# A change to a kernel

A Trainium2 kernel in raw Bass. Each change is traced through the code before it is run; then its result is given, and at the end why.

## The inputs

From the reference program:

~~~python
kernel_name = 'mk_flamingo_gated_d4_seqx_r8_1a2d3a'
~~~

The reference program's inputs, by name, type and shape:

~~~text
x: float32 [128, 64, 128]
ctx_768: float32 [128, 64, 96]
mask_BxS2_bk0: bool [128, 64]
mask_BxS2_bf1: bool [128, 64]
g_xattn: float32 [4]
g_ffn: float32 [4]
L0_xattn_W_q: float32 [128, 512]
L0_xattn_W_k: float32 [96, 512]
L0_xattn_W_v: float32 [96, 512]
L0_xattn_W_o: float32 [512, 128]
L0_xattn_b_o: float32 [128]
L0_ffn_sim_matrix: float32 [128, 16]
L0_ffn_gates: float32 [16]
L0_ffn_q_proj: float32 [16, 128, 64]
L0_ffn_k_proj: float32 [16, 128, 64]
L0_ffn_v_proj: float32 [16, 128, 64]
L0_ffn_o_proj: float32 [16, 64, 128]
L1_xattn_Wq: float32 [128, 512]
L1_xattn_Wk: float32 [96, 512]
L1_xattn_Wv: float32 [96, 512]
L1_xattn_Wo: float32 [512, 128]
L1_xattn_bo: float32 [128]
L1_ffn_w_freq_real: float32 [128, 128]
L1_ffn_w_freq_imag: float32 [128, 128]
L1_ffn_bias: float32 [128]
L2_xattn_Wq: float32 [128, 128]
L2_xattn_bq: float32 [128]
L2_xattn_Wk: float32 [96, 128]
L2_xattn_bk: float32 [128]
L2_xattn_Wv: float32 [96, 128]
L2_xattn_bv: float32 [128]
L2_xattn_Wo: float32 [128, 128]
L2_xattn_bo: float32 [128]
L2_ffn_gate_w: float32 [32, 128]
L2_ffn_gate_bias: float32 [32]
L2_ffn_expert_gate: float32 [32, 64, 128]
L2_ffn_expert_up: float32 [32, 64, 128]
L2_ffn_expert_down: float32 [32, 128, 64]
L2_ffn_shared_gate: float32 [128, 128]
L2_ffn_shared_up: float32 [128, 128]
L2_ffn_shared_down: float32 [128, 128]
L3_xattn_g_norm: float32 [128]
L3_xattn_null_kv: float32 [2, 64]
L3_xattn_Wq: float32 [128, 1024]
L3_xattn_Wkv: float32 [96, 2048]
L3_xattn_Wout: float32 [1024, 128]
L3_xattn_g_out: float32 [128]
L3_ffn_U1: float32 [128, 32]
L3_ffn_V1: float32 [32, 512]
L3_ffn_b1: float32 [512]
L3_ffn_U2: float32 [512, 32]
L3_ffn_V2: float32 [32, 128]
L3_ffn_b2: float32 [128]
~~~

## The kernel

This version passes the check below. Parts that the changes do not touch are left out, as marked.

~~~python
import concourse.bass as bass
from concourse import mybir
from contextlib import ExitStack
import numpy as np
FP = mybir.dt.float32
FR = mybir.dt.float32r
U8 = mybir.dt.uint8
ALU = mybir.AluOpType
ACT = mybir.ActivationFunctionType
AX = mybir.AxisListType
P = 128
S = 64
D = 128
DC = 96
TG = 4
GT = TG * P
HP = 8
DH = 64
NE0 = 16
QKV = 3 * DH
# ... lines 21 to 29 left out
class Chip:
    def __init__(self, nc, ctx):
        self.nc, self.ctx, self.own, self.w = nc, ctx, [], {}
    def sbuf(self, name, shape, dt=FP):
        return self.ctx.enter_context(self.nc.sbuf_tensor(name, shape, dt))
# ... lines 35 to 38 left out
    def open_work(self, n, parts=0):
        self.scope = ExitStack()
        self.opened += 1
        self.work = self.scope.enter_context(self.nc.sbuf_tensor(f"work{self.opened}", [P, n], FP))
        if parts:
            self.parts = self.scope.enter_context(self.nc.sbuf_tensor(f"parts{self.opened}", [P, parts], FR))
# ... lines 45 to 60 left out
def setup(c, d):
    nc = c.nc
    V, A, T, G = nc.vector, nc.scalar, nc.tensor, nc.gpsimd
    names = []
    def res(name, shape, dt=FP):
        t = c.sbuf(name, shape, dt)
        c.w[name] = t
        return t
# ... lines 69 to 71 left out
    res("tg", [P, 8])
    early = c.early = res("early", [P, 8 * 4 * D + NE0 * QKV + NE0 * DH // P * D])
    at = [0]
    def place(name, shape, parts=P):
        n = int(np.prod(shape))
        t = early[0:parts, at[0]:at[0] + n]
        c.w[name] = t if len(shape) == 1 else t.rearrange("p (a b) -> p a b", b=shape[-1])
        at[0] += n
    for n in ("l0", "l1"):
        place(n + "_wqT", [4, D]), place(n + "_wkT", [4, DC]), place(n + "_wvT", [4, DC]), place(n + "_wo", [4, D])
# ... lines 82 to 84 left out
    res("l3_wqT", [P, 8, D])
    res("l3_wkT", [P, 8, DC])
    res("l3_wvT", [P, 8, DC])
    res("l3_wo", [P, 8, D])
    res("l2_wq", [P, D]), res("l2_wk", [DC, D]), res("l2_wv", [DC, D]), res("l2_wo", [P, D])
# ... lines 90 to 93 left out
    res("l2_bcol", [P, 2])
    res("rows", [P, 7, D])
    res("hm", [P, 16])
    res("nksel", [P, 2])
    res("nvsel", [P, 8, 2, 16])
    res("nvcol", [P, 1])
    res("gnrow", [P, D])
# ... lines 101 to 106 stand in the diff
    res("eps", [P, TG])
    res("half", [P, 16])
    res("l0f_sim", [P, NE0])
    res("l0f_sig", [P, NE0])
    res("causal", [P, P])
    res("iota16", [P, NE0])
    res("l2f_wr", [P, NE2])
    res("l2f_bias", [P, NE2])
    res("tri4", [P, 4, 4])
    c.open_work(26 * 1024)
# ... lines 117 to 127 left out
    loads_small, loads_x, loads_big = [], [], []
    loads_small += [(c.w["ident"][:, :], d["ident"]), (c.w["tg"][:, :], d["gates"]), (c.w["rows"][:, :, :], d["rows"]),
                    (c.w["hm"][:, :], d["hm"]), (c.w["nksel"][:, :], d["nksel"]), (c.w["nvsel"][:, :, :, :], d["nvsel"]),
                    (c.w["nvcol"][:, :], d["nvcol"]), (c.w["gnrow"][:, :], d["gnrow"]), (c.w["l2_bcol"][:, :], d["l2_bcol"]),
                    (c.w["l3f_b1"][:, :], d["l3f_b1"]),
                    (dftc, d["dftc"]), (dfts, d["dfts"]), (wr, d["wr"]), (wi, d["wi"]),
                    (u1t, d["u1t"]), (v1, d["v1"]), (u2t, d["u2t"]), (v2, d["v2"]),
                    (c.w["l0f_sim"][:, :], d["sim"]), (c.w["l0f_sig"][:, :], d["gates0"]),
                    (c.w["causal"][:, :], d["causal"]), (c.w["iota16"][:, :], d["iota16"]),
                    (c.w["l2f_wr"][:, :], d["l2f_wr"]), (c.w["l2f_bias"][:, :], d["l2f_bias"]), (c.w["tri4"][:, :, :], d["tri4"]),
# ... lines 138 to 143 stand in the diff
    ld_small, ld_x, ld_big = c.sem("ld_small"), c.sem("ld_x"), c.sem("ld_big")
    xv = d["x"].rearrange("(n p) c -> p n c", p=P)
    consts, chain, pe, evac, ppow, vchain = (c.sem("su_" + n) for n in ("consts", "act", "pe", "evac", "pow", "dve"))
    with nc.Block() as block:
        @block.sync
        def _(sp):
            for dst, src in loads_small:
                sp.dma_start(dst, src).then_inc(ld_small, 16)
            sp.wait_ge(ld_small, 16 * len(loads_small))
            sp.wait_ge(ld_x, 16)
            sp.wait_ge(ld_big, 16 * len(loads_big))
        @block.scalar
        def _(act):
            act.dma_start(c.w["x"][:, :, :], xv).then_inc(ld_x, 16)
            for dst, src in loads_big:
                act.dma_start(dst, src).then_inc(ld_big, 16)
            act.wait_ge(ld_small, 16 * len(loads_small))
            A.activation(c.w["tg"][:, :], c.w["tg"][:, :], ACT.Tanh).then_inc(chain, 1)
            A.activation(c.w["l0f_sig"][:, :], c.w["l0f_sig"][:, :], ACT.Exp, scale=-1.0).then_inc(chain, 1)
        @block.gpsimd
        def _(pool):
            G.memset(ones, 1.0).then_inc(consts, 1)
            G.memset(c.w["half"][:, :], -0.5).then_inc(consts, 1)
            G.memset(c.zero[:, :], 0.0)
            G.memset(c.w["eps"][:, :], LN_EPS)
            pool.wait_ge(consts, 2)
            pool.wait_ge(vchain, 2)
            G.tensor_tensor(simn2, simn2, c.w["half"][:, :], ALU.pow).then_inc(ppow, 1)
# ... lines 172 to 228 left out
class Norm:
    def __init__(self, c, name, hn, bias_row=None, twice=False):
# ... lines 231 to 233 left out
        self.moments, self.rstd_ready, self.eps_added, self.biased, self.ready, self.bn = (
            c.sem(f"{name}_{n}") for n in ("moments", "rstd", "eps", "biased", "hn", "bn"))
# ... lines 236 to 241 left out
    def take_moments(self, ve, g, r=0):
        c, V = self.c, self.c.nc.vector
        e = g * self.n + r
        if r:
            ve.wait_ge(self.mid, g + 1)
        for t in range(TG):
            src = c.w["x"][:, bass.ds(g * TG + t, 1), :] if r == 0 else self.hn[:, t, :]
            last = V.bn_stats(c.st[:, t, :], src[:, 0, :] if r == 0 else src)
        last.then_inc(self.bn, 1)
        ve.wait_ge(self.bn, e + 1)
        V.memset(c.pause[:, 0:1], 0.0)
        for t in range(TG):
            last = V.bn_aggr(c.mv[:, t, :], c.st[:, t, :])
        last.then_inc(self.moments, 1)
    def scale(self, ve, g, r=0):
        c, V = self.c, self.c.nc.vector
        e = g * self.n + r
        ve.wait_ge(self.rstd_ready, e + 1)
        for t in range(TG):
            src = c.w["x"][:, bass.ds(g * TG + t, 1), :][:, 0, :] if r == 0 else self.hn[:, t, :]
            last = V.tensor_scalar(self.hn[:, t, :], src, c.mv[:, t, 0:1], c.rstd[:, t:t + 1],
                                   ALU.subtract, ALU.mult)
        last.then_inc(self.mid if self.twice and r == 0 else self.ready, 1)
    def rstd(self, pool, g, r=0):
        c, G = self.c, self.c.nc.gpsimd
        e = g * self.n + r
        pool.wait_ge(self.moments, e + 1)
        G.tensor_tensor(c.rstd[:, 0:TG], c.mv[:, :, 1], c.w["eps"][:, 0:TG], ALU.add).then_inc(self.eps_added, 1)
        pool.wait_ge(self.eps_added, e + 1)
        G.tensor_tensor(c.rstd[:, 0:TG], c.rstd[:, 0:TG], c.w["half"][:, 0:TG], ALU.pow).then_inc(self.rstd_ready, 1)
    def bias(self, pool, g):
        c, G = self.c, self.c.nc.gpsimd
        pool.wait_ge(self.ready, g + 1)
        G.tensor_tensor(self.xg(g), self.xg(g), bc(c.w["rows"][:, self.bias_row, :], 1, TG), ALU.add).then_inc(self.biased, 1)
# ... lines 276 to 286 left out
    T = c.nc.tensor
    T.matmul(out, lh, rh, start=True, stop=False)
    T.matmul(out, lh, rl, start=False, stop=False)
    return T.matmul(out, ll, rh, start=False, stop=True)
class Unit:
    def __init__(self, it, u, passes):
        self.it, self.u, self.passes = it, u, passes
# ... lines 294 to 296 left out
    def next(self):
        return Unit(self.it + 1, 0, self.passes) if self.u else Unit(self.it, 1, self.passes)
def attention(c, d, layer):
    nc = c.nc
    V, A, T, G = nc.vector, nc.scalar, nc.tensor, nc.gpsimd
    narrow = layer == 2
    null = layer == 3
    masked = layer in (0, 3)
    passes = 2 if layer >= 2 else 1
    units = c.ngroup * passes
    pre = f"a{layer}_"
    scale = 8 ** -0.5 if narrow else DH ** -0.5
# ... lines 309 to 336 left out
    bank = {"A": c.ps[:, 0, :], "B": c.ps[:, 1, :]}
    ps_s = c.ps[:, 2, :].rearrange("p (h k) -> p h k", k=S)
    ps_t = c.ps[:, 4:6, :].rearrange("p a (h k) -> p (a h) k", k=P)
    parts = 1 if narrow else 2
    ps_o = c.ps[:, 6, :].rearrange("p (j q) -> p j q", q=P)
    acc = c.ps[:, 7, :].rearrange("p (t c) -> p t c", c=D)
    norm = Norm(c, pre + "ln", hn, bias_row, twice=null)
# ... lines 344 to 346 left out
    full = {"A": sem("fullA"), "B": sem("fullB")}
    done = {"A": sem("doneA"), "B": sem("doneB")}
# ... lines 349 to 351 left out
    nm_ready = sem("nm") if masked else None
# ... lines 353 to 376 left out
    first = [("T", 0), ("q", 0), ("k", 0), ("v", 0), ("v", 1)] if narrow else sum(steps_of(0), [])
# ... lines 378 to 384 left out
        return un.next().next() if narrow and job[0] in "Tqk" else un.next()
# ... lines 386 to 429 left out
        return next(i for kind, _, _, i in rows[s][0] if kind == "T")
    def te_scores(te, n, un, t):
# ... lines 432 to 435 left out
        for j in range(1 if narrow else HP // 2):
            for b in range(2):
                half, s = slice(b * S, b * S + S), 2 * t + b
# ... lines 439 to 453 left out
    def two_on(un, t):
        return (un, t + 2) if t < 2 else (un.next(), t - 2)
# ... lines 456 to 463 left out
    def act_turned(act, un, t):
        act.wait_ge(ot_ready, un.g * TG + t + 1)
        A.activation(oT[:, 0, :], c.ps[:, 3, 0:P], ACT.Copy).then_inc(ot_out, 1)
    def te_step(te, it, un, t, last_pair):
        rows = table_last if last_pair else table
        n = it * 8 + (4 * un.u + t)
        end = last_pair and un.u == 1
        def scores_ahead():
            if t < 2 or not end:
                if t == 2:
                    te_wait_unit(te, it, un.next(), 4 * un.u + 1)
# ... lines 475 to 477 left out
        te.wait_ge(pt_out, n * parts + 1)
# ... lines 479 to 501 left out
        te.wait_ge(pt_out, n * parts + parts + 1)
        te.wait_ge(o_out, n + 1)
        if narrow:
            for b in range(2):
                half = slice(b * S, b * S + S)
# ... lines 507 to 509 left out
        else:
            for h in range(HP):
                half = slice(DH * (h % 2), DH * (h % 2) + DH)
# ... lines 513 to 585 left out
    def mask_keys(eng, pair, un, quarters, back=False):
# ... lines 587 to 596 left out
    def copy_q(act, pair):
        s, v, _ = taken("q", pair)
        act.wait_ge(s, v)
        A.activation(qT[1], qT[0], ACT.Copy).then_inc(q_copied, 1)
    def act_exp(act, n, t):
# ... lines 602 to 604 left out
        A.activation(pr[t % 2], sc, ACT.Exp, scale=1.0 if masked else scale).then_inc(exp_ready, 1)
    def ve_max(ve, n, un, t):
# ... lines 607 to 615 left out
        elif narrow:
            V.tensor_scalar(sc, ps_s, CLAMP / scale, -CLAMP / scale, ALU.min, ALU.max).then_inc(s_out, 1)
# ... lines 618 to 627 left out
        V.tensor_tensor(sc, src, bc(mx, 2, S), ALU.subtract).then_inc(sub_ready, 1)
    def ve_probs(ve, n, un, t, it=None):
# ... lines 630 to 643 left out
        for b in range(2):
            half = slice(b * S, b * S + S)
# ... lines 646 to 657 left out
    def ve_mask(ve, un):
        tiles = mask[:, bass.ds(un.g * TG, TG), :]
        V.tensor_scalar(nm[un.u], tiles, 1.0, -NEG, ALU.subtract, ALU.mult).then_inc(nm_ready, 1)
# ... lines 661 to 665 left out
    with nc.Block() as block:
        @block.sync
        def _(sp):
            def load(un):
                src = d["ctxT"][:, bass.ds(un.g * GT, GT)]
                if not narrow:
                    sp.dma_start(ctx[un.u][0:DC, :], src).then_inc(ctx_in[un.u], 16)
                    return
                for e in range(loads):
                    sp.dma_start(ctx[un.u][0:DC, :, e, :], src.rearrange("c (s k) -> c s k", k=S)).then_inc(ctx_in[un.u], 16)
            def vdone(it, row):
                jobs = (table_first if it is None else table)[row][0]
                kind, j, b, i = [job for job in jobs if job[0] == "v"][-1]
                sp.wait_ge(full[b], before(b, i, it) + 1)
            if layer == 0:
                sp.dma_start(mask[:, :, :], d["mask0"]).then_inc(mask_in, 16)
            elif layer == 3:
                sp.dma_start(mask[:, :, :], d["mask1"]).then_inc(mask_in, 16)
            if layer == 2:
                for dst, src in ((c.w["l2f_g"], d["l2f_g"]), (c.w["l2f_u"], d["l2f_u"]), (c.w["l2f_d"], d["l2f_d"])):
                    sp.dma_start(dst, src).then_inc(c.l2f_in, 16)
# ... lines 687 to 697 left out
        def _(pool):
# ... lines 699 to 701 left out
            def body(it, last_pair):
# ... lines 703 to 707 left out
                if null:
                    pool.wait_ge(fin_mv, it + 1)
                    G.tensor_tensor(c.rstd[:, TG:2 * TG], c.mv[:, :, 1], c.w["eps"][:, 0:TG], ALU.add).then_inc(fin_eps, 1)
                    pool.wait_ge(fin_eps, it + 1)
                    G.tensor_tensor(c.rstd[:, TG:2 * TG], c.rstd[:, TG:2 * TG], c.w["half"][:, 0:TG], ALU.pow)\
# ... lines 713 to 728 left out
        def _(act):
# ... lines 730 to 746 left out
            def body(it, last_pair):
                rows = table_last if last_pair else table
                for u in range(2):
                    for t in range(TG):
                        un, n = Unit(it, u, passes), it * 8 + (4 * u + t)
                        more = t < 2 or not (last_pair and u)
                        for a in range(parts):
                            act.wait_ge(pt_ready, n * parts + a + 1)
                            A.activation(ptT[:, 4 * a:4 * a + 4, :], ps_t[:, 4 * a:4 * a + 4, :], ACT.Copy).then_inc(pt_out, 1)
# ... lines 756 to 759 left out
                        if not narrow:
                            act.wait_ge(o_ready, n + 1)
                            A.activation(oT, ps_o, ACT.Copy).then_inc(o_out, 1)
# ... lines 763 to 778 left out
        def _(ve):
# ... lines 780 to 799 left out
            def body(it, last_pair):
                rows = table_last if last_pair else table
                for u in range(2):
                    for t in range(TG):
                        un, n = Unit(it, u, passes), it * 8 + (4 * u + t)
                        end = last_pair and u == 1
# ... lines 806 to 874 left out
def wide_attention(c, d, layer):
    nc = c.nc
    V, A, T, G = nc.vector, nc.scalar, nc.tensor, nc.gpsimd
    null = layer == 3
    masked = layer in (0, 3)
    passes = 2 if null else 1
    units = c.ngroup * passes
    NJ = HP // 2
    SW = S + 1 if null else S
    pre = f"a{layer}_"
    scale = DH ** -0.5
# ... lines 886 to 889 left out
    cs = w([GT])
# ... lines 891 to 899 left out
    ch, cl = [r([GT]) for _ in range(2)], [r([GT]) for _ in range(2)]
    vh, vl = [r([TG, 3, S]) for _ in range(2)], [r([TG, 3, S]) for _ in range(2)]
    ah, al, wh, wl = (r([passes, 2, NJ, D]) for _ in range(4))
# ... lines 903 to 912 left out
    norm = Norm(c, pre + "ln", hn, bias_row, twice=null)
    sem = lambda n: c.sem(pre + n)
    mask_in, cs_in, spread_ready = sem("mask_in"), sem("cs_in"), sem("spread")
    fold_ready, fold_out, fold_low = (sem(n) for n in ("fold", "fold_out", "fold_low"))
    ht_full, ht_out, high, low = (sem(n) for n in ("ht_full", "ht_out", "high", "low"))
# ... lines 918 to 922 left out
    z_ready, s0_ready, null_max, r0_ready, r_ready, r0t_ready, acc_out = (
# ... lines 924 to 926 left out
    def heads_of(un, t):
        return (un.next(), (4 + 2 * t, 5 + 2 * t)) if t < 2 else (un.next().next(), (2 * t - 4, 2 * t - 3))
    def has_heads(u, t, last):
        return not last or (u == 0 and t < 2)
    def two_on(un, t):
        return (un, t + 2) if t < 2 else (un.next(), t - 2)
    def one_on(un, t):
        return (un, t + 1) if t < TG - 1 else (un.next(), 0)
# ... lines 935 to 937 left out
        return t == 1 and u == passes - 1 and not last if passes == 2 else t == 1 and not (last and u == 1)
    first = Unit(0, 0, passes)
    with nc.Block() as block:
        @block.sync
        def _(sp):
            def load(dst, s, un):
# ... lines 944 to 953 stand in the diff
                    un = Unit(it, u, passes)
                    if not (u == 1 and isinstance(it, int) and it == units // 2 - 2):
                        sp.wait_ge(low, un.k + 3)
                        load(cs, cs_in, un.next().next().next())
            n = units // 2
            body(0, False)
            if n > 3:
                with sp.Fori(1, n - 2) as it:
                    body(it, False)
# ... lines 963 to 973 stand in the diff
                st = src[un.u][0:DC, :].bitcast(FP).rearrange("c (t b k) -> c t b k", b=2, k=S)
                zero = c.zero[0:DC, :].rearrange("c (t b k) -> c t b k", b=2, k=S)
                G.tensor_tensor(dst[un.u][0:DC, :, 0:2, :], st, zero, ALU.add)
                G.tensor_tensor(dst[un.u][0:DC, :, 2, :], st[:, :, 0, :], zero[:, :, 0, :], ALU.add).then_inc(spread_ready, 1)
            def scale_probs(n, un, t):
                pool.wait_ge(rec_ready, n + 1)
                if null:
                    if t == 0 and un.p == 0:
                        need(pool, r_ready, un.g)
                    G.tensor_tensor(r0[:, t, un.p * HP:(un.p + 1) * HP], pr[t % 2][:, :, S], rec[t % 2], ALU.mult).then_inc(r0_ready, 1)
                G.tensor_tensor(pn[t % 2], pr[t % 2][:, :, 0:S], bc(rec[t % 2], 2, S), ALU.mult).then_inc(p_ready, 1)
            def both_halves(g):
                pool.wait_ge(acc_out, g + 1)
                G.tensor_tensor(y, y, y2, ALU.add).then_inc(fin_sum, 1)
            def finish(g):
                pool.wait_ge(fin_mv, g + 1)
                G.tensor_tensor(frstd, fmv[:, :, 1], c.w["eps"][:, 0:TG], ALU.add).then_inc(fin_eps, 1)
                pool.wait_ge(fin_eps, g + 1)
                G.tensor_tensor(frstd, frstd, c.w["half"][:, 0:TG], ALU.pow).then_inc(fin_rstd, 1)
            def add(g):
                xg = norm.xg(g)
                pool.wait_ge(fin_y, g + 1)
# ... lines 996 to 1011 stand in the diff
                        un, n = Unit(it, u, passes), it * 8 + (4 * u + t)
                        end = last and u == 1
                        if not (end and t == TG - 1):
                            scale_probs(n + 1, *one_on(un, t))
                        if t == 1 and not last:
                            pool.wait_ge(s_ready, n + 1)
                            split(un.next().next())
                        if t == 3 and not last:
                            pool.wait_ge(v_full[1], n + 1)
                            spread(un.next().next(), 0), spread(un.next().next(), 1)
                        if null:
# ... lines 1023 to 1029 left out
                            if not last and u == 0 and t >= 2:
                                norm.rstd(pool, it + 1, t - 2)
                        elif not last:
                            if t == 0:
                                norm.rstd(pool, un.k + 2)
                            if t == 2:
                                norm.bias(pool, un.k + 2)
# ... lines 1037 to 1040 left out
        def _(te):
            def turn(g):
                te.wait_ge(norm.ready, g + 1)
                for t in range(TG):
                    last = T.transpose(ps_t[:, t, :], hn[:, t, :], c.w["ident"][:, :])
                last.then_inc(ht_full, 1)
            def null_scores(g, n):
                te.wait_ge(ht_out, g + 1)
                need(te, sub_ready, n)
                for t in range(TG):
                    for b in range(2):
                        half, cols = slice(b * S, b * S + S), slice(t * P + b * S, t * P + b * S + S)
                        last = T.matmul(c.ps[half, 3, t * 2 * HP:(t + 1) * 2 * HP], hT[:, cols], pairs_of(c.w["l3_wnull"][:, :], b),
                                        start=True, stop=True)
                last.then_inc(z_ready, 1)
            def key_job(un, h):
                e, j = h % 2, h // 2
                need(te, k_done[e], un.k * 4 + j)
                lhs = [a[0:DC, un.p, e, j, :] for a in (ah, al)]
                product3(c, ps_k[e], lhs, (ch[un.u][0:DC, :], cl[un.u][0:DC, :])).then_inc(k_full[e], 1)
            def value_jobs(n, un, t):
                if t == 0:
                    te.wait_ge(spread_ready, un.k * 2 + 2)
                for e in range(2):
                    need(te, v_done[e], n)
                    lhs = [v[un.u][0:DC, t, e:e + 2, :].rearrange("c b k -> c (b k)") for v in (vh, vl)]
                    rhs = [v[0:DC, un.p, e, :, :].rearrange("p j c -> p (j c)") for v in (wh, wl)]
                    product3(c, ps_v[e], lhs, rhs).then_inc(v_full[e], 1)
# ... lines 1069 to 1073 left out
                    last = T.matmul(ps_s[b * S:b * S + S, :, :], hT[:, cols], keys, start=True, stop=True)
                last.then_inc(s_ready, 1)
            i = 0
            for p in range(passes):
                for lhs, rhs in ((wkT, wqT), (wvT, wo)):
                    need(te, fold_out, i - 1)
                    need(te, fold_low, i - 1)
                    for j in range(NJ):
                        for e in range(2):
                            half = slice(e * DH, e * DH + DH)
                            last = T.matmul(c.ps[0:DC, 2 * (i % 2) + e, j * D:(j + 1) * D], lhs[half, p * NJ + j, :], rhs[half, p * NJ + j, :],
# ... lines 1085 to 1108 stand in the diff
                        step(it, u, t, last)
            def step(it, u, t, last):
                un, n, s = Unit(it, u, passes), it * 8 + (4 * u + t), 4 * u + t
                end = last and u == 1
                te.wait_ge(p_ready, n + 1)
                need(te, pt_out, n)
                if t == 2 and not end:
                    te.wait_ge(ht_out, un.next().g + 1)
                if null and t == 0 and u == 0:
                    need(te, r0t_ready, un.g)
                for j in range(NJ):
                    tr = T.transpose(ps_t[:, j, :], pn[t % 2][:, 2 * j:2 * j + 2, :], c.w["ident"][:, :])
                tr.then_inc(pt_ready, 1)
                if t < 2 or not end:
                    if t == 2:
                        for e in range(2):
                            te.wait_ge(k_done[e], un.k * 4 + 8)
                        if null and un.p == 1:
                            te.wait_ge(s0_ready, un.g + 2)
                    scores(n + 2, *two_on(un, t))
# ... lines 1129 to 1140 left out
                for j in range(NJ):
                    for b in range(2):
                        for p in range(2):
                            half, rows = slice(b * S, b * S + S), slice(p * S, p * S + S)
# ... lines 1145 to 1147 left out
                if null and group_end:
                    te.wait_ge(r0t_ready, un.g + 1)
                    for tt in range(TG):
                        for b in range(2):
                            half, cols = slice(b * S, b * S + S), slice(tt * P + b * S, tt * P + b * S + S)
# ... lines 1153 to 1156 left out
                if turns(u, t, last):
                    turn(un.g + 1)
                if not (end and t == TG - 1):
                    value_jobs(n + 1, *one_on(un, t))
                if has_heads(u, t, last):
                    target, hs = heads_of(un, t)
                    if t == 2:
                        te.wait_ge(low, target.k + 1)
                    for h in hs:
                        key_job(target, h)
                if null and turns(u, t, last):
                    null_scores(un.g + 1, n + 3)
            by_twos(te, units // 2, body)
        @block.scalar
        def _(act):
            def take_key(un, h):
                act.wait_ge(k_full[h % 2], un.k * 4 + h // 2 + 1)
                A.activation(kp[un.u][:, h, :], ps_k[h % 2], ACT.Copy).then_inc(k_done[h % 2], 1)
            def take_values(n, t):
                for e in range(2):
                    act.wait_ge(v_full[e], n + 1)
                    A.activation(vp[t % 2][:, e, :, :].rearrange("p j c -> p (j c)"), ps_v[e], ACT.Copy).then_inc(v_done[e], 1)
            def take_hT(g):
                act.wait_ge(ht_full, g + 1)
                A.activation(hT, c.ps[:, 4, :], ACT.Copy).then_inc(ht_out, 1)
            def take_null(g):
                act.wait_ge(z_ready, g + 1)
                A.activation(s0.rearrange("p t h -> p (t h)"), c.ps[:, 3, 0:TG * 2 * HP], ACT.Copy, scale=scale).then_inc(s0_ready, 1)
# ... lines 1185 to 1190 stand in the diff
                    act.wait_ge(fold_ready, i + 1)
                    for e in range(2):
# ... lines 1193 to 1205 stand in the diff
            def left_over(it, u, t, last):
                un = Unit(it, u, passes)
                if t == 0 and u == 0:
                    return [(un.next(), 2), (un.next(), 3)] if not (isinstance(it, int) and it == 0) else []
                if t == 0:
                    return [(un.next(), 2), (un.next(), 3)] if not last else []
# ... lines 1212 to 1215 left out
            def body(it, last):
                for u in range(2):
                    for t in range(TG):
                        un, n = Unit(it, u, passes), it * 8 + (4 * u + t)
                        end = last and u == 1
                        act.wait_ge(pt_ready, n + 1)
                        A.activation(ptT[t % 2].rearrange("p j q -> p (j q)"), c.ps[:, 4, :], ACT.Copy).then_inc(pt_out, 1)
                        for target, h in left_over(it, u, t, last):
                            take_key(target, h)
                        if null and t == TG - 1 and u == 1:
                            act.wait_ge(r_ready, un.g + 1)
                            A.activation(r0T[0:2 * HP, :], c.ps[0:2 * HP, 4, :], ACT.Copy).then_inc(r0t_ready, 1)
                        if turns(u, t, last):
                            take_hT(un.g + 1)
                        if null and t == TG - 1 and u == 1:
                            act.wait_ge(acc_ready, un.g + 1)
                            need(act, added, un.g)
                            for dst, half in ((y, 6), (y2, 7)):
# ... lines 1234 to 1247 left out
        def _(ve):
            def mask_rows(un):
                tiles = mask[:, bass.ds(un.g * TG, TG), :]
                V.tensor_scalar(nm[un.u], tiles, 1.0, -NEG, ALU.subtract, ALU.mult).then_inc(nm_ready, 1)
            def shift(n, un, t):
                if masked and t == 0:
                    ve.wait_ge(nm_ready, un.k + 1)
                ve.wait_ge(s_ready, n + 1)
                need(ve, exp_ready, n - 1)
                if masked:
                    V.scalar_tensor_tensor(out=ps_s, in0=ps_s, scalar=scale, in1=bc(nm[un.u][:, t, :], 1, HP),
                                           op0=ALU.mult, op1=ALU.add).then_inc(s_read, 1)
                    ve.wait_ge(s_read, n + 1)
                V.tensor_reduce(mx[t % 2], ps_s, AX.X, ALU.max).then_inc(max_ready, 1)
                ve.wait_ge(max_ready, n + 1)
                if null:
                    logits = s0[:, t, un.p * HP:(un.p + 1) * HP]
                    ve.wait_ge(s0_ready, un.g + 1)
                    V.tensor_tensor(mx[t % 2], mx[t % 2], logits, ALU.max).then_inc(null_max, 1)
                    ve.wait_ge(null_max, n + 1)
                    V.tensor_tensor(sc[t % 2][:, :, S], logits, mx[t % 2], ALU.subtract)
                V.tensor_tensor(sc[t % 2][:, :, 0:S], ps_s, bc(mx[t % 2], 2, S), ALU.subtract).then_inc(sub_ready, 1)
            def sums(n, t):
                ve.wait_ge(exp_ready, n + 1)
                need(ve, p_ready, n - 1)
                V.tensor_reduce(den[t % 2], pr[t % 2], AX.X, ALU.add).then_inc(sum_ready, 1)
                ve.wait_ge(sum_ready, n + 1)
                V.reciprocal(rec[t % 2], den[t % 2]).then_inc(rec_ready, 1)
            def add(un):
# ... lines 1277 to 1279 left out
                V.scalar_tensor_tensor(out=xg, in0=acc[0], scalar=c.w["tg"][:, layer:layer + 1], in1=xg,
                                       op0=ALU.mult, op1=ALU.add).then_inc(half_added, 1)
                ve.wait_ge(half_added, un.g + 1)
                V.scalar_tensor_tensor(out=xg, in0=acc[1], scalar=c.w["tg"][:, layer:layer + 1], in1=xg,
# ... lines 1284 to 1290 left out
                V.memset(c.pause[:, 0:1], 0.0)
                for t in range(TG):
                    last = V.bn_aggr(fmv[:, t, :], fst[:, t, :])
                last.then_inc(fin_mv, 1)
            def finish_scale(g):
                ve.wait_ge(fin_rstd, g + 1)
# ... lines 1297 to 1323 stand in the diff
                        un, n = Unit(it, u, passes), it * 8 + (4 * u + t)
# ... lines 1325 to 1330 stand in the diff
                                finish_moments(it - 1)
                            if prior and u == 0 and t == 2:
                                finish_scale(it - 1)
                            if not last and u == 0 and t == 2:
                                norm.take_moments(ve, it + 1)
                            if not last and u == 0 and t == 3:
                                norm.scale(ve, it + 1)
                                norm.take_moments(ve, it + 1, 1)
                            if not last and u == 1 and t == 0:
                                norm.scale(ve, it + 1, 1)
                        elif not last:
                            if t == 0:
                                norm.take_moments(ve, un.k + 2)
# ... lines 1344 to 1353 stand in the diff
            if null:
                finish_moments(c.ngroup - 1), finish_scale(c.ngroup - 1)
def by_pairs(eng, n, body):
    if n > 2:
        with eng.Fori(0, n // 2 - 1) as it:
            body(it * 2, 0, False)
# ... lines 1360 to 1362 left out
def dense(c, d, layer):
    nc = c.nc
    V, A, T, G = nc.vector, nc.scalar, nc.tensor, nc.gpsimd
    pre = f"f{layer}_"
    hidden = layer == 3
    n, gate = c.ngroup, 4 + layer
    w = c.carve()
    hn = w([TG, P])
    hT = [w([GT]), w([GT])]
    hid = [w([4, GT]), w([4, GT])] if hidden else None
    ps_t, acc = c.ps[:, 0, :], [c.ps[:, 1, :], c.ps[:, 2, :]]
    ps_h = [c.ps[:, 4 + j, :] for j in range(4)]
    norm = Norm(c, pre + "ln", hn, {1: 2, 3: 4}[layer])
# ... lines 1376 to 1378 left out
    with nc.Block() as block:
        if hidden:
            @block.sync
            def _(sp):
                out = d["out"].rearrange("(n p) c -> p n c", p=P)
                def send(g):
                    sp.wait_ge(added, g + 2)
                    sp.dma_start(out[:, bass.ds(g * TG, TG), :], norm.xg(g)).then_inc(stored, 16)
                with sp.Fori(0, n) as g:
                    send(g)
                sp.wait_ge(stored, 16 * n)
# ... lines 1390 to 1394 left out
        def _(te):
# ... lines 1396 to 1410 left out
            def body(g, u, last_pair):
                te.wait_ge(added, g + 1)
                for j in range(4 if hidden else 1):
# ... lines 1414 to 1419 left out
                    for t in range(TG):
                        lhs = (hid[u][:, j, :] if hidden else hT[u])[:, t * P:(t + 1) * P]
# ... lines 1422 to 1428 left out
        def _(act):
            def take_hT(g, u):
                act.wait_ge(t_ready, g + 1)
                A.activation(hT[u], ps_t, ACT.Copy).then_inc(t_out, 1)
            def gelu(g, u, j):
                act.wait_ge(h_ready, g * 4 + j + 1)
                A.activation(hid[u][:, j, :], ps_h[j], ACT.Gelu_apprx_tanh, bias=c.w["l3f_b1"][:, j:j + 1]).then_inc(h_out, 1)
# ... lines 1436 to 1462 left out
def experts(c, d):
    nc = c.nc
    V, A, T, G = nc.vector, nc.scalar, nc.tensor, nc.gpsimd
# ... lines 1466 to 1484 left out
    norm = Norm(c, "f2_ln", hn)
# ... lines 1486 to 1490 left out
    high_ready, low_ready, w_high, w_low = sem("high"), sem("low"), sem("w_high"), sem("w_low")
    def ahead(g, u, s):
        return (g, u, s + 2) if s + 2 < NS else (g + 1, 1 - u, s + 2 - NS)
    with nc.Block() as block:
# ... lines 1495 to 1499 left out
        def _(te):
# ... lines 1501 to 1512 left out
            def gate_up(g, u, s):
# ... lines 1514 to 1520 left out
                lhs = hTh[u][:, rows], hTl[u][:, rows]
                product3(c, ps_g[s % 2][:, 0:width], lhs, (wgh[:, cols], wgl[:, cols]))
                product3(c, ps_u[s % 2][:, 0:width], lhs, (wuh[:, cols], wul[:, cols])).then_inc(gu_ready, 1)
# ... lines 1524 to 1527 left out
            def body(g, u, last_pair):
                end = last_pair and u == 1
# ... lines 1530 to 1550 left out
        def _(act):
            def take_hT(g, u):
                act.wait_ge(x_ready, g * 2 + 1)
                A.activation(hT[u], ps_x, ACT.Copy).then_inc(x_out, 1)
# ... lines 1555 to 1558 left out
            def sigmoid_exp(g):
                act.wait_ge(x_ready, g * 2 + 2)
                A.activation(den.rearrange("p t e -> p (t e)"), ps_x[:, 0:TG * NE2], ACT.Exp, scale=-1.0).then_inc(x_out, 1)
            act.sem_inc(added, 1)
            take_hT(0, 0), sigmoid_exp(0), silu(0, 0), silu(0, 1)
            def body(g, u, last_pair):
                end = last_pair and u == 1
                for s in range(NS):
                    width = blocks[s % NB][1]
                    act.wait_ge(at_ready, g * NS + s + 1)
                    A.activation(aT[s % 2][:, 0:width // P, :].rearrange("p j q -> p (j q)"), ps_a[s % 2][:, 0:width],
                                 ACT.Copy).then_inc(at_out, 1)
# ... lines 1571 to 1579 left out
        def _(ve):
# ... lines 1581 to 1583 left out
            def mults(g, u, s):
# ... lines 1585 to 1588 left out
                first = V.tensor_tensor(out, sg[s % 2][:, 0:width], ps_u[s % 2][:, 0:width], ALU.mult)
                first.then_inc(u_read, 1)
# ... lines 1591 to 1599 left out
            def routing(g, u, part):
                ch = lambda i, ins: chained(g, i, ins)
# ... lines 1602 to 1661 left out
            def split(g, u):
                ve.wait_ge(x_out, g * 2 + 1)
                split_high(c, hTh[u], hT[u]).then_inc(high_ready, 1)
                ve.wait_ge(high_ready, g + 1)
                split_low(c, hTl[u], hT[u], hTh[u]).then_inc(low_ready, 1)
# ... lines 1667 to 1678 left out
            def body(g, u, last_pair):
                end = last_pair and u == 1
# ... lines 1681 to 1695 left out
def gated_attention(c, d):
    nc = c.nc
    V, A, T, G = nc.vector, nc.scalar, nc.tensor, nc.gpsimd
# ... lines 1699 to 1705 left out
    wh, wl = r([NE0 * QKV]), r([NE0 * QKV])
# ... lines 1707 to 1713 left out
    lg, gated, active, l2, key, first, fb = (w([TG, NE0]) for _ in range(7))
# ... lines 1715 to 1717 left out
    norm = Norm(c, "f0_ln", hn)
# ... lines 1719 to 1727 left out
    high_ready, low_ready, w_high, w_low = sem("high"), sem("low"), sem("w_high"), sem("w_low")
    gexp, first_read = sem("gexp"), sem("first")
# ... lines 1730 to 1733 left out
    with nc.Block() as block:
        @block.gpsimd
        def _(pool):
            def row_norms(g):
                pool.wait_ge(n2_ready, g * TG + TG)
                G.tensor_tensor(rn_wait, c.zero[:, 0:TG], c.zero[:, 0:TG], ALU.add)
                G.tensor_scalar(rn, n2, 1e-24, None, ALU.max).then_inc(rn_ready, 1)
                pool.wait_ge(rn_ready, g * 2 + 1)
                G.tensor_tensor(rn, rn, c.w["half"][:, 0:TG], ALU.pow).then_inc(rn_ready, 1)
# ... lines 1743 to 1748 left out
        def _(te):
# ... lines 1750 to 1760 left out
            def project(g, u, t, j):
# ... lines 1762 to 1769 left out
                product3(c, ps_z[j % 4], (hTh[u][:, rows], hTl[u][:, rows]), (wh[:, cols], wl[:, cols])).then_inc(z_ready, 1)
# ... lines 1771 to 1795 left out
            def body(g, u, last_pair):
                last = last_pair and u == 1
                for t in range(TG):
                    end = last and t == TG - 1
# ... lines 1800 to 1838 left out
        def _(act):
            def take_hT(g, u):
                act.wait_ge(m_ready, g + 1)
                A.activation(hT[u], ps_m, ACT.Copy).then_inc(m_out, 1)
# ... lines 1843 to 1849 left out
            def take_mixed(m):
                for q in range(2):
                    act.wait_ge(mt_ready, m * 2 + q + 2)
                    A.activation(mT[:, 4 * q:4 * q + 4, :].rearrange("p j q -> p (j q)"), ps_m, ACT.Copy).then_inc(mt_out, 1)
# ... lines 1854 to 1857 left out
            def first_sums(g, u, t):
# ... lines 1859 to 1862 left out
                for e in range(2):
                    A.activation(part_sum[t % 2][e], ps_z[0][:, e * QKV:(e + 1) * QKV], ACT.Copy,
                                 scale=rw[u][:, t, e:e + 1]).then_inc(first_read, 1)
            take_hT(0, 0), squares(0), gate_exp(0), first_sums(0, 0, 0)
            def body(g, u, last_pair):
                for t in range(TG):
# ... lines 1869 to 1872 left out
                    A.activation(qkT, ps_x[:, 0:2 * P], ACT.Copy).then_inc(qkt_out, 1)
# ... lines 1874 to 1876 left out
                    A.activation(ex, sm, ACT.Exp, bias=nmx[:, 0:1], accum_out=esum[:, 0:1]).then_inc(exp_ready, 1)
                    act.wait_ge(pt_ready, m + 1)
                    A.activation(pT, ps_x[:, 3 * P:4 * P], ACT.Copy).then_inc(pt_out, 1)
# ... lines 1880 to 1889 left out
        def _(ve):
            def routing(g, u, part):
# ... lines 1892 to 1894 left out
                if part == 0:
# ... lines 1896 to 1900 left out
                    V.tensor_tensor(lg, lg, bc(c.w["l0f_sig"][:, :], 1, TG), ALU.subtract).then_inc(link, 1)
# ... lines 1902 to 1912 left out
                elif part == 3:
# ... lines 1914 to 1916 left out
                    V.tensor_tensor(first, key, bc(km, 2, NE0), ALU.is_equal).then_inc(link, 1)
                elif part == 4:
                    after(6)
                    V.scalar_tensor_tensor(out=l2, in0=first, scalar=-1e30, in1=lg, op0=ALU.mult, op1=ALU.add).then_inc(link, 1)
# ... lines 1921 to 1933 left out
                elif part == 7:
                    after(12)
                    V.tensor_tensor(fb, fb, first, ALU.add).then_inc(link, 1)
# ... lines 1937 to 1939 left out
                elif part == 8:
                    after(14)
                    V.tensor_tensor(active, active, fb, ALU.add)
                    V.tensor_tensor(gated, gated, bc(m1, 2, NE0), ALU.subtract).then_inc(link, 1)
# ... lines 1944 to 1971 left out
            def split(g, u):
                ve.wait_ge(m_out, g + 1)
                split_high(c, hTh[u], hT[u]).then_inc(high_ready, 1)
                ve.wait_ge(high_ready, g + 1)
                split_low(c, hTl[u], hT[u], hTh[u]).then_inc(low_ready, 1)
            norm.vector(ve, 0)
            split_high(c, wh, c.w["l0f_w"]).then_inc(w_high, 1)
            ve.wait_ge(w_high, 1)
            split_low(c, wl, c.w["l0f_w"], wh).then_inc(w_low, 1)
# ... lines 1981 to 1986 left out
            def body(g, u, last_pair):
                more = not (last_pair and u == 1)
                for t in range(TG):
                    end = not more and t == TG - 1
                    m = g * TG + t
                    z = nxt(g, u, t)
                    def sums(*js):
                        if not end:
                            for j in js:
                                add_up(*z, j)
# ... lines 1997 to 2028 left out
                    if t == 3 and not last_pair:
                        ve.wait_ge(n2_ready, g * TG + 2 * TG)
                        norm.scale(ve, g + 2)
# ... lines 2032 to 2041 left out
def program(nc, d, layers=range(8)):
    ctx = ExitStack()
    with ctx:
# ... lines 2045 to 2047 left out
        c.ps = ctx.enter_context(nc.psum_tensor("ps", [P, 8, 512], FP))
        c.st = c.sbuf("st", [P, TG, 6])
        c.mv = c.sbuf("mv", [P, TG, 2])
        c.rstd = c.sbuf("rstd", [P, 2 * TG])
        c.zero = c.sbuf("zero", [P, 512])
        c.mask = c.sbuf("mask", [P, c.ntile, S], U8)
        c.pause = c.sbuf("pause", [1, 2])
        c.l2f_in = c.sem("l2f_in")
        c.own, c.opened = [], 0
        setup(c, d)
# ... lines 2058 to 2064 stand in the diff
                attention(c, d, layer // 2)
            elif layer == 1:
                gated_attention(c, d)
            elif layer in (3, 7):
                dense(c, d, layer // 2)
            elif layer == 5:
                experts(c, d)
# ... lines 2072 to 2077 left out
def store(c, d):
    out = c.sem("out")
    with c.nc.Block() as block:
        @block.sync
        def _(sp):
            sp.dma_start(d["out"].rearrange("(n p) c -> p n c", p=P), c.w["x"][:, :, :]).then_inc(out, 16)
            sp.wait_ge(out, 16)
def layouts(i):
# ... lines 2086 to 2090 left out
    a["ctxT"] = ca(i["ctx_768"].reshape(nb * S, DC).T)
# ... lines 2092 to 2145 left out
~~~

## The check

Each version is built for the chip and then run in the instruction-level simulator with its race detector on. The run must end, and the outputs must be finite and agree with the reference within bounds. A version can fail by a data race, a semaphore race, a deadlock, NaN or inf, wrong values, a read of memory that it has not written, or a refusal by the build. The simulator fills memory that was never written with NaN and refuses most reads of bytes that still belong to an earlier tile. The race detector takes semaphore waits and drains, with what follows from them, as order. Queue order serves between TensorE's matmuls and transposes, except in the row-tile case below; on another engine it does not order a compute instruction's write after an earlier compute instruction's read, whatever the distance. It also counts as data races, when nothing orders them, two engines on one PSUM bank and 32-partition quadrant, reads included; two matmuls from different row tiles of one tiling mode into one bank and quadrant; and two Pool instructions in which different Q7 cores both read or both write the same 16 partitions, the cores being counted from each operand's start partition. A wait on an engine's compute instruction covers its earlier compute instructions. Most reads of SBUF or PSUM bytes last written under another tensor's name are refused, padding included.

## Change 1, to the kernel above

~~~diff
--- before.py
+++ after.py
@@ -101,6 +101,7 @@
     res("l3_wnull", [P, 16])
     res("l3_nwo", [16, 2, D])
     res("l1f_g", [P, D])
+    c.ctx01 = res("ctx01", [P, 2, GT])
     res("l3f_w1", [P, 512])
     res("l3f_w2", [P, 4, D])
     res("l3f_b1", [P, 4])
@@ -138,6 +139,7 @@
                     (c.w["l3_wqT"], d["l3_wqT"]), (c.w["l3_wo"], d["l3_wo"])]
     for n in ("l0_wqT", "l0_wkT", "l0_wvT", "l0_wo"):
         loads_big.append((c.w[n], d[n]))
+    loads_big.append((c.ctx01[0:DC, :, :].rearrange("p a b -> p (a b)"), d["ctxT"][:, 0:2 * GT]))
     loads_big += [(c.w["l0f_w"], d["l0f_w"]), (c.w["l0f_o"], d["l0f_o"])]
     for n in ("l1_wqT", "l1_wkT", "l1_wvT", "l1_wo", "l2_wq", "l2_wk", "l2_wv", "l2_wo", "l3_wkT", "l3_wvT"):
         loads_big.append((c.w[n], d[n]))
@@ -944,10 +946,6 @@
                 sp.dma_start(dst[0:DC, :], d["ctxT"][:, bass.ds(un.g * GT, GT)]).then_inc(s, 16)
             if masked:
                 sp.dma_start(mask[:, :, :], d["mask0" if layer == 0 else "mask1"]).then_inc(mask_in, 16)
-            load(cs, cs_in, first)
-            sp.wait_ge(low, 1)
-            load(cs, cs_in, first.next())
-            sp.wait_ge(low, 2)
             load(cs, cs_in, first.next().next())
             def body(it, last):
                 for u in range(2):
@@ -963,11 +961,12 @@
             body(n - 2, False)
         @block.gpsimd
         def _(pool):
-            def split(un):
-                pool.wait_ge(cs_in, (un.k + 1) * 16)
-                G.tensor_tensor(ch[un.u][0:DC, :], cs[0:DC, :], c.zero[0:DC, 0:GT], ALU.add).then_inc(high, 1)
+            def split(un, raw=cs):
+                if raw is cs:
+                    pool.wait_ge(cs_in, (un.k - 1) * 16)
+                G.tensor_tensor(ch[un.u][0:DC, :], raw[0:DC, :], c.zero[0:DC, 0:GT], ALU.add).then_inc(high, 1)
                 pool.wait_ge(high, un.k + 1)
-                G.tensor_tensor(cl[un.u][0:DC, :], cs[0:DC, :], ch[un.u][0:DC, :].bitcast(FP), ALU.subtract).then_inc(low, 1)
+                G.tensor_tensor(cl[un.u][0:DC, :], raw[0:DC, :], ch[un.u][0:DC, :].bitcast(FP), ALU.subtract).then_inc(low, 1)
             def spread(un, part):
                 pool.wait_ge((high, low)[part], un.k + 1)
                 src, dst = ((ch, vh), (cl, vl))[part]
@@ -996,16 +995,16 @@
                 G.tensor_tensor(y, y, bc(c.w["rows"][:, 5, :], 1, TG), ALU.mult).then_inc(fin_yg, 1)
                 pool.wait_ge(fin_yg, g + 1)
                 G.tensor_tensor(xg, xg, y, ALU.add).then_inc(added, 1)
-            split(first)
-            norm.rstd(pool, 0)
+            for r in range(norm.n):
+                norm.rstd(pool, 0, r)
             spread(first, 0), spread(first, 1)
-            split(first.next())
-            if null:
-                norm.rstd(pool, 0, 1)
-            else:
-                norm.bias(pool, 0), norm.rstd(pool, 1), norm.bias(pool, 1)
+            split(first.next(), c.ctx01[:, 0 if null else 1, :])
+            if not null:
+                norm.rstd(pool, 1), norm.bias(pool, 0)
+            spread(first.next(), 0), spread(first.next(), 1)
             scale_probs(0, first, 0)
-            spread(first.next(), 0), spread(first.next(), 1)
+            if not null:
+                norm.bias(pool, 1)
             def body(it, last):
                 for u in range(2):
                     for t in range(TG):
@@ -1085,24 +1084,25 @@
                                             start=True, stop=True)
                     last.then_inc(fold_ready, 1)
                     i += 1
-            turn(0)
             te.wait_ge(low, 1)
-            te.wait_ge(fold_out, 2 * passes)
-            te.wait_ge(fold_low, 2 * passes)
+            te.wait_ge(fold_low, 1)
             for h in range(HP):
+                if h == 4 and not null:
+                    turn(0)
                 key_job(first, h)
+            if null:
+                turn(0), null_scores(0, 0)
+                te.wait_ge(s0_ready, 1)
             te.wait_ge(ht_out, 1)
-            if null:
-                null_scores(0, 0)
-                te.wait_ge(s0_ready, 1)
             for e in range(2):
                 te.wait_ge(k_done[e], 4)
             scores(0, first, 0)
+            te.wait_ge(fold_low, 2 * passes)
             value_jobs(0, first, 0)
             te.wait_ge(low, 2)
-            for h in range(4):
-                key_job(first.next(), h)
+            key_job(first.next(), 0), key_job(first.next(), 1)
             scores(1, first, 1)
+            key_job(first.next(), 2), key_job(first.next(), 3)
             def body(it, last):
                 for u in range(2):
                     for t in range(TG):
@@ -1185,6 +1185,7 @@
             def probs(n, t):
                 act.wait_ge(sub_ready, n + 1)
                 A.activation(pr[t % 2], sc[t % 2], ACT.Exp, scale=1.0 if masked else scale).then_inc(exp_ready, 1)
+            A.activation(ch[0][0:DC, :], c.ctx01[0:DC, 0, :], ACT.Copy).then_inc(high, 1)
             i = 0
             for p in range(passes):
                 for dst in (ah, wh):
@@ -1193,13 +1194,14 @@
                         last = A.activation(dst[0:DC, p, e, :, :].rearrange("p j c -> p (j c)"), c.ps[0:DC, 2 * (i % 2) + e, :], ACT.Copy)
                     last.then_inc(fold_out, 1)
                     i += 1
-            take_hT(0)
             for h in range(HP):
+                if h == 4 and not null:
+                    take_hT(0)
                 take_key(first, h)
             if null:
-                take_null(0)
+                take_hT(0), take_null(0)
+            take_values(0, 0)
             probs(0, 0)
-            take_values(0, 0)
             for h in range(4):
                 take_key(first.next(), h)
             probs(1, 1)
@@ -1297,27 +1299,32 @@
                 for t in range(TG):
                     last = V.tensor_scalar(y[:, t, :], y[:, t, :], fmv[:, t, 0:1], frstd[:, t:t + 1], ALU.subtract, ALU.mult)
                 last.then_inc(fin_y, 1)
-            norm.take_moments(ve, 0), norm.scale(ve, 0)
+            def fold_rest(i, high_part, low_part):
+                ve.wait_ge(fold_out, i + 1)
+                for e in range(2):
+                    last = V.tensor_tensor(low_part[0:DC, i // 2, e, :, :].rearrange("p j c -> p (j c)"), c.ps[0:DC, 2 * (i % 2) + e, :],
+                                           high_part[0:DC, i // 2, e, :, :].rearrange("p j c -> p (j c)").bitcast(FP), ALU.subtract)
+                last.then_inc(fold_low, 1)
+            norm.take_moments(ve, 0)
+            ve.wait_ge(high, 1)
+            V.tensor_tensor(cl[0][0:DC, :], c.ctx01[0:DC, 0, :], ch[0][0:DC, :].bitcast(FP), ALU.subtract).then_inc(low, 1)
+            fold_rest(0, ah, al)
+            norm.scale(ve, 0)
             if null:
-                norm.take_moments(ve, 0, 1), norm.scale(ve, 0, 1)
-            i = 0
-            for p in range(passes):
-                for high_part, low_part in ((ah, al), (wh, wl)):
-                    ve.wait_ge(fold_out, i + 1)
-                    for e in range(2):
-                        last = V.tensor_tensor(low_part[0:DC, p, e, :, :].rearrange("p j c -> p (j c)"), c.ps[0:DC, 2 * (i % 2) + e, :],
-                                               high_part[0:DC, p, e, :, :].rearrange("p j c -> p (j c)").bitcast(FP), ALU.subtract)
-                    last.then_inc(fold_low, 1)
-                    i += 1
+                norm.take_moments(ve, 0, 1)
+            fold_rest(1, wh, wl)
+            if null:
+                norm.scale(ve, 0, 1)
+                fold_rest(2, ah, al), fold_rest(3, wh, wl)
             if masked:
                 ve.wait_ge(mask_in, 16)
                 mask_rows(first)
             if not null:
                 norm.take_moments(ve, 1)
+            shift(0, first, 0), sums(0, 0), shift(1, first, 1)
+            if not null:
                 ve.wait_ge(ht_full, 1)
                 norm.scale(ve, 1)
-            shift(0, first, 0), shift(1, first, 1)
-            sums(0, 0)
             def body(it, last):
                 for u in range(2):
                     for t in range(TG):
@@ -1325,6 +1332,10 @@
                         end = last and u == 1
                         if not (end and t == TG - 1):
                             sums(n + 1, t + 1)
+                        if t < 2 or not end:
+                            if t == 2 and masked:
+                                mask_rows(un.next())
+                            shift(n + 2, *two_on(un, t))
                         if null:
                             prior = not (isinstance(it, int) and it == 0)
                             if prior and u == 0 and t == 1:
@@ -1344,10 +1355,6 @@
                             if t == 2:
                                 ve.wait_ge(ht_full, un.k + 2)
                                 norm.scale(ve, un.k + 2)
-                        if t < 2 or not end:
-                            if t == 2 and masked:
-                                mask_rows(un.next())
-                            shift(n + 2, *two_on(un, t))
                         if not null and t == TG - 1:
                             add(un)
             by_twos(ve, units // 2, body)
@@ -2058,7 +2065,7 @@
         c.close_work()
         for layer in layers:
             parts = {0: 4 * GT + 12 * P * 2 + 32 * D, 1: 4 * GT + 2 * NE0 * QKV, 2: 4 * GT + 12 * P * 2 + 32 * D, 5: 4 * GT + 4 * W2N, 6: 4 * GT + 12 * P * 2 + 64 * D}
-            c.open_work({0: 18 * 1024, 2: 18 * 1024, 6: 13 * 1024, 1: 12 * 1024, 5: 12 * 1024}.get(layer, 26 * 1024), parts.get(layer, 0))
+            c.open_work({0: 17 * 1024, 2: 17 * 1024, 6: 13 * 1024, 1: 12 * 1024, 5: 12 * 1024}.get(layer, 26 * 1024), parts.get(layer, 0))
             if layer in (0, 2, 6):
                 wide_attention(c, d, layer // 2)
             elif layer == 4:
~~~

### Trace

1. Hunks in order.
   - `setup`: new SBUF tensor `ctx01` [P, 2, GT] (4096 B per partition), plus one `loads_big` entry that fills partitions 0:96 with the first 1024 columns of `ctxT`.
   - sync: the loads of `cs` for units 0 and 1 go, with `low >= 1` and `low >= 2`.
   - Pool: `split` takes `raw` and its wait becomes `(un.k - 1) * 16`. The prologue drops `split(first)` and is reordered.
   - TensorE: `turn(0)` moves. The waits `fold_out >= 2*passes` and `fold_low >= 2*passes` before the key jobs become `fold_low >= 1`, and `fold_low >= 2*passes` now stands before `value_jobs(0)`.
   - ScalarE: writes `ch[0]` (`high`), reorders `take_hT`, `take_null`, `take_values`.
   - VectorE: writes `cl[0]` (`low`). The fold remainders are interleaved with the norm, and `shift` moves ahead of the norm work in the body.
   - `program`: work for layers 0 and 2 shrinks from 18K to 17K floats.

2. Space. Parts for layers 0 and 2: 2048 + 3072 + 4096 = 9216 floats. Work plus parts before: 18432 + 9216 = 27648 floats = 110592 B. After: 17408 + 9216 = 26624 floats = 106496 B. Layer 6 holds 13312 + 2048 + 3072 + 8192 = 26624 floats, and dense layers and setup 26624. Of the sizes that can be formed, the peak falls by 4096 B, which is what `ctx01` adds. Whether the carve of layers 0 and 2 fits in 17408 floats lies partly in lines left out. A tally of the named tiles (two key buffers 8192, values 2048, score/probability buffers at most 4096, `hn`, `hT`, `cs`, `nm` 2048) is at most near 16.4K, so no overflow shows.

3. `ctx01` written before read? `loads_big.append((c.ctx01[0:DC, :, :]..., d["ctxT"][:, 0:2 * GT]))` fills 96 partitions, and every reader uses `0:DC`. The sync engine waits `ld_big >= 16 * len(loads_big)` before the block ends, and the length is taken after the append. For the null layer, units 0 and 1 are both group 0, hence index 0; otherwise unit 1 is group 1, index 1. The columns match.

4. `cs_in` count. The first load is unit 2 and raises it to 16; `split` of k=2 waits (2-1)*16 = 16. Sync then waits `low >= 0 + 3` and loads unit 3 (32), and `split` of k=3 waits 32. The next load follows `low >= k + 3`, after both reads of `cs`. Consistent.

5. Mixed increments of `high` and `low`. ScalarE gives `high` 1 and VectorE gives `low` 1. Pool's `split(first.next(), ...)` stands behind `spread(first, 0), spread(first, 1)`, which wait `high >= 1` and `low >= 1`. Pool's increments are therefore always second, and no wait can be met by the wrong one. `ch[0]` is read by VectorE after `ve.wait_ge(high, 1)`. Operands are SBUF starting at partition 0, legal for both engines.

6. Can the prologue deadlock? Null layer: VectorE needs `high` 1, `fold_out` 1, then rstd from Pool, which now issues `rstd(0,0)` and `rstd(0,1)` with moments 1 and 2. `scale(0,1)` follows `fold_rest(1)`, which needs only `fold_out` 2. TensorE key jobs drain through `take_key`, then `turn(0)`. Score 1 needs VectorE's `shift(0)`, and `sums(0)` needs `probs(0)`, which ScalarE issues after `take_values(0, 0)`. Nothing closes a cycle. Non-null: `norm.rstd(pool, 1)` waits moments 2, given before the shifts; `bias(pool, 1)` comes after `scale_probs(0)` and waits `ready` 2, given after `ht_full` 1. It completes.

7. What protects the fold banks now? Fold i writes `c.ps[0:DC, 2 * (i % 2) + e, ...]`: i=0 and i=2 use banks 0,1; i=1 and i=3 use banks 2,3. ScalarE copies each pair (`fold_out`), then VectorE subtracts from the same pair (`fold_low`). In the null layer `passes = 2`, so there are four folds. The guard is `need(te, fold_out, i - 1)` and `need(te, fold_low, i - 1)`; at i=3 it means 2 of each. The body of `need` is left out, but `need(te, v_done[e], n)` for job n fixes its sense as a wait for that count.

8. Null layer, TensorE after the fold loop. The waits are `te.wait_ge(low, 1)` and `te.wait_ge(fold_low, 1)`, both already weaker than the value 2 seen at i=3. Then `key_job(first, 0)` and `key_job(first, 1)` run with `need(te, k_done[e], 0)`, no wait, and write `ps_k[0]` and `ps_k[1]`. At that point folds 2 and 3 may be unread: fold 2 in banks 0,1 needs `fold_out` 3 and `fold_low` 3, fold 3 in banks 2,3 needs 4 of each.

9. Could `ps_k` avoid all four banks, since its definition is not printed? Bank 4 is the transpose bank (`c.ps[:, 4, :]` read into `hT` and `ptT`). Banks 6 and 7 are the accumulators (`((y, 6), (y2, 7))`). That leaves 0, 1, 2, 3 and 5 for two key banks, two value banks and the scores, each output being 512 fp32 = one bank. Only bank 5 lies outside the fold banks, so at least one of the two key banks is a fold bank. Whichever it is, fold 2 or fold 3 still has reads there that no wait on TensorE covers. With keys in 0,1, `key_job(first, 0)` overwrites bank 0 while ScalarE's copy and VectorE's subtraction of fold 2 are pending. Removing `te.wait_ge(fold_out, 2 * passes)` and its `fold_low` partner opened this. The Trainium skill's PSUM page says two engines on one bank and quadrant at the same time are a collision and must be guarded by semaphore; the fold covers partitions 0:96 and the key output 128, so quadrants overlap.

10. Is layer 0 clean? `passes = 1`: keys in 0,1 would be covered by `fold_low >= 1`. Scores are a second question. `null_scores` writes bank 3 behind `need(te, sub_ready, n)`, the counter that frees the score bank, so `ps_s` appears to be bank 3. `scores(0, first, 0)` waits `ht_out`, `k_done` 4 and the norm, all reachable before VectorE's `fold_rest(1, wh, wl)`: that comes after `norm.scale(ve, 0)`, and `fold_low >= 2` is waited only after the scores. If the bank is 3, this races already in layer 0.

11. Null layer again: `null_scores(0, 0)` certainly writes bank 3 (`c.ps[half, 3, ...]`). It needs `ready` 1, given by `norm.scale(ve, 0, 1)` before `fold_rest(2, ...)` and `fold_rest(3, ...)`. VectorE's read of bank 3 for fold 3 comes later with no wait from TensorE. This is a third unordered pair, and here every bank number is printed.

12. Body reorder: `shift(n + 2)` after `sums(n + 1)` waits `s_ready` n+3, and TensorE issues those scores early in step n. `mask_rows(un.next())` keeps its place before the shift. No fault appears here.

13. Weighing. Counts, semaphores and space hold. The shortened wait leaves fold banks unprotected: surely in the null layer through the key jobs and the bank 3 write, probably in layer 0 through the scores. The race detector should report a TensorE write against a ScalarE or VectorE read in one PSUM bank, before any value is compared.

Verdict before the run: it fails with a data race (chance of passing: 4 in 100).

### Result

The version failed with a data race.

~~~text
PsumBankConflict: PSUM bank conflict (core 0): PE WRITE(ps) and the earlier DVE READ(ps) both use PSUM bank 2, partitions 0-31, and nothing orders them: the earlier instruction is DVE instruction #41 and engine PE is only synchronized with DVE instructions through #36.
Prior Instruction I-2098 : DVE TensorTensor wait:S[a0_fold_out]>=2 out=[dt.float32r@parts2_set+8192:[[9216, 96], [1, 512]]] in=[dt.float32@ps_set+1024:[[4096, 96], [1, 512]], dt.float32@parts2_set+7168:[[9216, 96], [1, 512]]] op=AluOpType.subtract 
Current Instruction I-487 :  PE Matmult wait:S[a0_fold_low]>=1 out=[dt.float32@ps_set+1024:[[4096, 128], [1, 512]]] in=[dt.float32r@parts2_set:[[9216, 96], [1, 512]], dt.float32r@parts2_set+5120:[[9216, 96], [1, 128]]] start_tensor_calc=True stop_tensor_calc=False tile_size=(128, 128) tile_position=(0, 0) 
~~~

## Trying a fix

The message is from layer 0 (`a0_fold_out`). The DVE subtraction waits `fold_out >= 2` and reads element 1024, bank 2: fold 1, `e = 0`. The PE matmul waits `fold_low >= 1` and writes 512 columns at 1024. Its operand at 5120 is the start of `ah` by the printed order of tiles, so this is `key_job(first, 0)`, and `ps_k[0]` is bank 2. Step 8 names the shortened wait, but only for the null layer; step 10 looked to the scores in layer 0. The change replaced the `2 * passes` waits by `te.wait_ge(fold_low, 1)`. With the banks left as they are, the repair must cover every fold before the first key job and the bank 3 write. Full `fold_low` also covers `fold_out`, since VectorE waits for each copy. Moving fold banks would rest on `ps_k[1]` and `ps_v`, which are not printed.

~~~diff
--- before.py
+++ after.py
@@ -1086,5 +1086,5 @@
                     i += 1
             te.wait_ge(low, 1)
-            te.wait_ge(fold_low, 1)
+            te.wait_ge(fold_low, 2 * passes)
             for h in range(HP):
                 if h == 4 and not null:
@@ -1098,5 +1098,4 @@
                 te.wait_ge(k_done[e], 4)
             scores(0, first, 0)
-            te.wait_ge(fold_low, 2 * passes)
             value_jobs(0, first, 0)
             te.wait_ge(low, 2)
~~~

`fold_low` reaches 2 or 4 only after all fold reads, so keys, scores and null scores follow them. VectorE reaches the last fold with waits on Pool's rstd, ScalarE and earlier folds, none of which needs a key job, so no cycle forms. The later wait becomes redundant and goes. The preloaded context, the split over engines and the reordered prologue stay. The remaining risk is a second fault in the reordered prologue or left-out lines. Chance of passing: 86 in 100.

The patched version passed the check.

The run shows that the patched version passes the check in the simulator; it was not run on a chip. The patch cures the fault: `ps_k[0]` is bank 2, the first of the two banks of every odd fold, and the last fold is odd in both round counts, so the first key job needs the last `fold_low`. The same wait covers the bank 3 write of `null_scores(0, 0)`. It gives up the overlap of key jobs with the folds that VectorE has not yet read. No run tested the other hunks alone.

## Why change 1 failed

The deciding rule is on the Trainium skill's PSUM page: a TensorE write and a VectorE or ScalarE access to one bank and quadrant need a semaphore between them. Before the change, `fold_out` and `fold_low` at `2 * passes` held the key jobs behind every fold read. A chip can be harmed: the page describes a collision error when the two accesses coincide, and an early key product can also replace fold values before `wl` is formed.

The trace in hindsight. Step 9 came closest: the shortened wait lets a key job write an unread fold bank. It leaned on the unprinted `ps_k`, its example with `key_job(first, 0)` in bank 0 is not the bank that the message shows, and the run stopped before its null-layer pairs.

Step 10's "keys in 0,1 would be covered" holds only for a bank guess that is false: `key_job(first, 0)` writes bank 2, so layer 0 already fails there, a pair that the step missed. Step 13 repeats the miss with "probably in layer 0 through the scores". Step 8's "both already weaker than the value 2" is false for `low`, a different semaphore; only `fold_low >= 1` is weaker.

Step 11's bank 3 pair is sound by the code, and the wait in the patched version closes it too. Step 2's tally near 16.4K rested on left-out lines; the run shows that the kernel built. The score bank of step 10 stays unprinted.

To carry over. When a wait after a double-buffered PSUM stage is lowered from all rounds to the first, list every bank the later rounds still hold and every TensorE write before the full wait, in each layer's round count, starting with the writes that have no wait of their own.
